# A change to a kernel

A Trainium2 kernel in raw Bass for eight cores. Each change is traced through the code before it is run; then its result is given, and at the end why.

## The inputs

From the reference program:

~~~python
kernel_name = 'mk_hybrid_d1_jaxref_r8_d0d799'
~~~

The reference program's inputs, by name, type and shape, before any split over the cores:

~~~text
L0_attn_a_x: float32 [4, 512, 256]
L0_attn_a_Wq_sem: float32 [128, 256]
L0_attn_a_Wk_sem: float32 [128, 256]
L0_attn_a_Wq_geo: float32 [128, 256]
L0_attn_a_Wk_geo: float32 [128, 256]
L0_attn_a_Wv: float32 [256, 256]
L0_attn_a_Wo: float32 [256, 256]
L0_attn_b_Wqg: float32 [256, 3072]
L0_attn_b_Wkv: float32 [256, 3072]
L0_attn_b_Wo: float32 [2048, 256]
L0_attn_b_ls_iaw: float32 [16]
L0_attn_b_ls_hws: float32 [16]
L0_ffn_w1: float32 [704, 256]
L0_ffn_w2: float32 [704, 256]
L0_ffn_w3: float32 [256, 704]
~~~

## The kernel

This version passes the check below. Parts that the changes do not touch are left out, as marked.

~~~python
from contextlib import ExitStack
import concourse.bass as bass
from concourse import mybir
F32 = mybir.dt.float32
F32R = mybir.dt.float32r
BF16 = mybir.dt.bfloat16
ALU = mybir.AluOpType
ACT = mybir.ActivationFunctionType
AX = mybir.AxisListType
P = 128
B, S, DM = 4, 512, 256
H = 16
NCORES = 8
HALVES = NCORES // B
OWN = S // HALVES
TB, TO = S // P, OWN // P
KD = DM // P
DH = 16
NG, GH = 4, 4
HALF = DH // 2
MROWS = 2
PIECE = 2
KROWS = 3 * DH
PIECES = H // PIECE
MASKED = -1e30
DK, DV = 64, 128
NPAIR = H // 2
PW = 2 * (DK + 2 * DV)
KC, VC, GC = 0, 2 * DK, 2 * DK + 2 * DV
QW = 2 * 2 * DK
FF = 704
NF = -(-FF // P)
FP = NF * P
LN_EPS, Q_EPS, NORM_EPS = 1e-5, 1e-8, 1e-12
def program(nc, x, consts, own, wqk, wv, wo_a, w12, w3, wb, wq, ls, out):
    ctx = ExitStack()
    with ctx:
        def sb(name, shape, dt=F32):
            return ctx.enter_context(nc.sbuf_tensor(name, shape, dt))
        def sem(name):
            return ctx.enter_context(nc.semaphore(name))
# ... lines 42 to 52 left out
        ident = sb("ident", [P, P])[:, :]
# ... lines 54 to 58 left out
        zero = sb("zero", [P, 1])
# ... lines 60 to 72 left out
        total = sb("total", [P, 3])
        thr = sb("thr", [P, 3, 3])
        mx = sb("mx", [P, PIECE * TB])
        m2 = sb("m2", [P, MROWS * PIECE * TB], F32R)
        mT = sb("mT", [MROWS * PIECE * TB, P])
        rden = sb("rden", [P, TB, GH])
        region = ExitStack()
        def sa(name, shape, dt=F32):
            return region.enter_context(nc.sbuf_tensor(name, shape, dt))
# ... lines 82 to 86 left out
        U = sa("U", [P, 2 * GH * 1280])
        PT = U[:, :].rearrange("p (b g c) -> p b g c", b=2, g=GH)
        wqk_raw, wv_raw, woa_raw = U[:, 0:1536], U[:, 1536:2048], U[:, 2048:2560]
        trig = U[:, 2560:3584].rearrange("p (i t) -> p i t", i=2)
        rot = U[:, 3584:5632].rearrange("p (u y t) -> p u y t", u=2, y=2)
        parts = U[:, 5632:9728].rearrange("p (g a t) -> p g a t", g=NG, a=2)
        vg = sa("vg", [P, TB, H, 2 * DH])
        OTs = sa("OTs", [P, 2, S])
        att = sa("att", [P, TB, DM])
        qs = sa("qs", [P, NG, GH, S], F32R)
        ks = sa("ks", [P, NG, GH, S], F32R)
        region.close()
        w_raw = [sb(f"w_raw{i}", [P, KD * PW + 2 * DM]) for i in range(2)]
        qw_raw = sb("qw_raw", [P, KD * QW])
# ... lines 101 to 126 left out
        bias = [sb(f"bias{i}", [P, TB, 2]) for i in range(2)]
# ... lines 128 to 138 left out
        psum = ctx.enter_context(nc.psum_tensor("psum", [P, 8 * 512], F32))
        bank = [psum[:, i * 512:(i + 1) * 512] for i in range(8)]
        x_in = [sem(f"x_in{h}") for h in range(2)]
        (ident_in, mask_in, ones_in, trig_in, wv_in, woa_in, ls_in, y_out) = (sem(n) for n in (
            "ident_in", "mask_in", "ones_in", "trig_in", "wv_in", "woa_in", "ls_in", "y_out"))
        wqk_in = [sem(f"wqk_in{k}") for k in range(KD)]
        ffn_in = [sem(f"ffn_in{w}") for w in range(3)]
        (half_set, warm_set, mask_zero, bf_const, qs_zero, trig_one, ks_warm, wq_zero, wa_hi, wa_lo) = (sem(n) for n in (
            "half_set", "warm_set", "mask_zero", "bf_const", "qs_zero", "trig_one", "ks_warm", "wq_zero", "wa_hi", "wa_lo"))
        wq_hi = [sem(f"wq_hi{k}") for k in range(KD)]
        wq_lo = [sem(f"wq_lo{k}") for k in range(KD)]
        (as_done, as_tot, tot_out, thr_set, below_set, wq_set) = (sem(n) for n in (
            "as_done", "as_tot", "tot_out", "thr_set", "below_set", "wq_set"))
        (ln_stats, ln_mv, ln_eps, ln_rstd, ln_xn, ln_tp, ln_hi, ln_lo) = (sem(n) for n in (
            "ln_stats", "ln_mv", "ln_eps", "ln_rstd", "ln_xn", "ln_tp", "ln_hi", "ln_lo"))
        (pj_mm, pj_t, pj_rot, pj_hi, pj_lo, v_mm, v_out, vg_pad, ks_ones) = (sem(n) for n in (
            "pj_mm", "pj_t", "pj_rot", "pj_hi", "pj_lo", "v_mm", "v_out", "vg_pad", "ks_ones"))
        stack_in = [sem(f"stack_in{g}") for g in range(NG)]
        (p1_mm, p1_red, m_split, m_tr, m_copied) = (sem(n) for n in (
            "p1_mm", "p1_red", "m_split", "m_tr", "m_copied"))
        m_in = [sem(f"m_in{q}") for q in range(PIECES)]
        wb_in = [sem(f"wb_in{i}") for i in range(2)]
        (p2_mm, p2_exp, pv_mm, ot_copied, ot_tr, den_inv, att_set, at_tr, at_hi, at_lo, oa_mm, x_a) = (sem(n) for n in (
            "p2_mm", "p2_exp", "pv_mm", "ot_copied", "ot_tr", "den_inv", "att_set", "at_tr", "at_hi", "at_lo", "oa_mm", "x_a"))
# ... lines 163 to 183 left out
        P2_AT = [0, 512, 1024, 896]
        OT_BANK, TR_BANK = 3, 7
        V_BANKS, OUT_BANKS = [2, 3], [4, 5]
        PJ_BANKS = ((2, 3), (4, 5), (6, 7), (0, 1))
        STEPS = NG * GH
        LAG = 4
        STACKED = 6 * 16
        PLAIN, SWAPPED = 0, 1
        def of_groups(w, k, kind, y):
            tiles = w[:, k * 1024:(k + 1) * 1024].rearrange("p (g i s y c) -> p g i s y c", g=NG, i=2, s=2, y=2)
            return tiles[:, :, kind, :, y, :]
        def wqk_of(k, m):
            return wqk_raw[:, k * 768:(k + 1) * 768].rearrange("p (s m g c) -> p m g s c", s=2, m=3, g=NG)[:, m]
        WQK = ((PLAIN, 0, 0), (PLAIN, 1, 1), (SWAPPED, 1, 2))
        DOWN_BANKS = [4, 7]
        V_AT, XB, YB, ZB = 0, 2, 3, 4
        SIM_BANKS = [5, 6]
        def out_bank(n):
            return ZB if n < H - 1 else XB
        AGG_BANKS = [7, 5]
        KSS_BANK, KSS_AT = 5, OWN
        NSS_BANK, NSS_AT = 7, OWN
        LN_TILES = (TB, TB, TB, TO)
        LN_BEFORE = (0, TB, 2 * TB, 3 * TB, 3 * TB + TO)
        OWN_BANK = 7
        LN_BANKS = ((0, 1), (5, 6), (5, 6), (5, 6))
        FFN_TOK = (S, OWN)
        def ln_rows(u):
            return xres if u < 3 else res
# ... lines 213 to 216 left out
            return range(n * h, n * (h + 1)), slice(n * P * h, n * P * (h + 1)), LN_BEFORE[u] + n * (h + 1)
        def wcols(w, k, c, n):
            return w[:, k * PW + c:k * PW + c + n]
        def stack_row(eng, g, s, slot, a):
            eng.dma_start((qs, ks)[s][slot * DH:(slot + 1) * DH, g, :, :].rearrange("p h t -> p (h t)").bitcast(F32),
                          parts[64 * s:64 * (s + 1), g, a]).then_inc(stack_in[g], 16)
        @block.sync
        def _(sp):
            for h in range(2):
                tiles = ln_half(0, h)[0]
                sp.dma_start(xres[:, tiles.start:tiles.stop, :],
                             x.rearrange("(t p) c -> p t c", p=P)[:, tiles.start:tiles.stop, :]).then_inc(x_in[h], 16)
            sp.dma_start(ident, consts[:, 0:P]).then_inc(ident_in, 16)
            for k in range(KD):
                sp.dma_start(wqk_raw[:, k * 768:(k + 1) * 768], wqk[k * P:(k + 1) * P, :]).then_inc(wqk_in[k], 16)
            sp.wait_ge(trig_one, 1)
            for r in (32, 96):
                sp.dma_start(trig[r:r + 32], consts[r:r + 32, 3 * P:3 * P + 2 * S].rearrange("p (i c) -> p i c", i=2)).then_inc(trig_in, 16)
            sp.dma_start(ones, consts[:, 2 * P:3 * P]).then_inc(ones_in, 16)
            sp.dma_start(wv_raw.rearrange("p (k c) -> p k c", k=KD),
                         wv.rearrange("(k p) c -> p k c", p=P)).then_inc(wv_in, 16)
            sp.wait_ge(mask_zero, 1)
            sp.dma_start(maskrow[:, S - P:S], consts[:, P:2 * P]).then_inc(mask_in, 16)
            sp.dma_start(woa_raw.rearrange("p (k c) -> p k c", k=KD),
                         wo_a.rearrange("(k p) c -> p k c", p=P)).then_inc(woa_in, 16)
            sp.wait_ge(ks_warm, 1)
            sp.wait_ge(ks_ones, 1)
            sp.wait_ge(qs_zero, 2)
            sp.dma_start(w12_raw[:, 0], w12[0].rearrange("(k p) f -> p k f", p=P)).then_inc(ffn_in[0], 16)
            sp.dma_start(w12_raw[:, 1], w12[1].rearrange("(k p) f -> p k f", p=P)).then_inc(ffn_in[1], 16)
            for g in range(NG):
                sp.wait_ge(pj_hi, g + 1)
                for s, slot in ((0, 0), (1, 1), (0, 2), (1, 0)):
                    stack_row(sp, g, s, slot, 0)
                sp.wait_ge(pj_lo, g + 1)
                for s, slot in ((0, 1), (1, 2)):
                    stack_row(sp, g, s, slot, 1)
            sp.dma_start(w3_raw, w3.rearrange("(f p) c -> p f c", p=P)).then_inc(ffn_in[2], 16)
            sp.dma_start(ls_sb[:, :, :], ls).then_inc(ls_in, 16)
            sp.dma_start(own_sb[:, :], own).then_inc(ls_in, 16)
            sp.dma_start(headsum[:, :], consts[:, 3 * P + 2 * S:3 * P + 2 * S + 2]).then_inc(ls_in, 16)
            sp.wait_ge(wq_set, 2)
            for p in range(NPAIR):
                if p == 1:
                    sp.wait_ge(wq_set, 3)
                if p >= 2:
                    sp.wait_ge(w_hi_set, 2 * (p - 1))
                    sp.wait_ge(w_lo_set, 4 * (p - 1))
                sp.dma_start(w_raw[p % 2][:, :], wb[p]).then_inc(wb_in[p % 2], 16)
                if p % 2 == 0:
                    if p:
                        sp.wait_ge(qw_hi_set, p // 2)
                        sp.wait_ge(qw_lo_set, p // 2)
                    else:
                        sp.wait_ge(wq_set, 3)
                    sp.dma_start(qw_raw[:, :], wq[p // 2]).then_inc(qw_in, 16)
            for t in range(TO):
                sp.wait_ge(x_f, 2 + t + 1)
                sp.dma_start(out[t * P:(t + 1) * P, :], res[:, t, :]).then_inc(y_out, 16)
            sp.wait_ge(y_out, TO * 16)
        @block.gpsimd
        def _(pool):
# ... lines 279 to 283 left out
            for k in range(KD):
                pool.memset(of_groups(big_hi, k, SWAPPED, 0).bitcast(F32), 0.0).then_inc(wq_zero, 1)
                pool.memset(of_groups(big_lo, k, SWAPPED, 0).bitcast(F32), 0.0).then_inc(wq_zero, 1)
            pool.memset(ks[:, 2:NG, :, :].bitcast(F32), 1.0).then_inc(ks_ones, 1)
            pool.wait_ge(half_set, 3)
            def ln_rstd_of(u):
                for h in range(2):
                    tiles, _, done = ln_half(u, h)
                    at = slice(tiles.start, tiles.stop)
                    pool.wait_ge(ln_mv, done)
                    pool.tensor_tensor(varied[:, at], mv[:, at, 1], eps[:, at], ALU.add).then_inc(ln_eps, 1)
                    pool.wait_ge(ln_eps, 2 * u + h + 1)
                    pool.tensor_tensor(rstd[:, at], varied[:, at], expo[:, at], ALU.pow).then_inc(ln_rstd, 1)
            ln_rstd_of(0)
            for i, (kind, y, m) in enumerate(WQK):
                pool.wait_ge(wq_hi[0], i + 1)
                pool.tensor_tensor(of_groups(big_lo, 0, kind, y), wqk_of(0, m), of_groups(big_hi, 0, kind, y).bitcast(F32),
                                   ALU.subtract).then_inc(wq_lo[0], 1)
# ... lines 302 to 314 left out
            pool.tensor_scalar(thr[:, 1, :], thr[:, 0, :], 0.5, None, ALU.mult).then_inc(thr_set, 1)
            pool.tensor_scalar(thr[:, 2, :], thr[:, 0, :], -0.5, None, ALU.mult).then_inc(thr_set, 1)
            pool.wait_ge(ls_in, 3 * 16)
            pool.wait_ge(ident_in, 16)
            for i in range(HALVES):
                pool.tensor_scalar(own_ident[:, i, :], ident, own_sb[:, i:i + 1], None, ALU.mult).then_inc(ident_set, 1)
            ln_rstd_of(1)
# ... lines 322 to 395 left out
        @block.scalar
        def _(act):
            act.preload_act_table(ACT.Exp)
            act.wait_ge(warm_set, 2)
            for i in range(2):
                act.activation(qs[:, 2 * i:2 * i + 2].rearrange("p k h t -> p (k h t)"), zero[:, :].broadcast_to([P, 2 * GH * S]),
                               ACT.Copy).then_inc(qs_zero, 1)
            act.wait_ge(wqk_in[0], 16)
            for kind, y, m in WQK:
                act.activation(of_groups(big_hi, 0, kind, y), wqk_of(0, m), ACT.Copy).then_inc(wq_hi[0], 1)
# ... lines 406 to 421 left out
            def sum_weights(w):
                act.wait_ge(ffn_in[w], 16)
                act.activation(quantized[w], raw[w], ACT.Abs, accum_out=asum[:, w:w + 1]).then_inc(as_done, 1)
            act.wait_ge(woa_in, 16)
            act.activation(woa_hi[:, :, :].rearrange("p k c -> p (k c)"), woa_raw, ACT.Copy).then_inc(wa_hi, 1)
            for g in range(NG):
                act.wait_ge(pj_rot, g + 1)
                act.activation(parts[:, g, 0].bitcast(F32R), rot[:, g % 2, 1], ACT.Copy).then_inc(pj_hi, 1)
                if g in (1, 2):
                    sum_weights(g - 1)
            def values_copied(i):
                act.wait_ge(v_mm, i + 1)
                act.activation(vg[:, 2 * i:2 * i + 2, :, 0:DH], bank[V_BANKS[i]].rearrange("p (t h d) -> p t h d", t=2, d=DH),
                               ACT.Copy).then_inc(v_out, 1)
            act.wait_ge(vg_pad, 2)
            values_copied(0)
            def max_out(q):
                k, g = divmod(PIECE * q, GH)
                act.wait_ge(m_tr, q + 1)
                if q >= 1:
                    act.wait_ge(m_in[q - 1], 16)
                act.activation(mT[:, :], bank[TR_BANK][0:MROWS * PIECE * TB, 0:P], ACT.Copy).then_inc(m_copied, 1)
                act.wait_ge(m_copied, q + 1)
                act.wait_ge(p1_red, 3 * PIECE * (q + 1))
                act.dma_start(qs[KROWS:KROWS + MROWS, k, g:g + PIECE, :].rearrange("p h t -> p (h t)").bitcast(F32),
                              mT[:, :]).then_inc(m_in[q], 16)
            def exps(u):
                k, g = divmod(u, GH)
                for j in range(3):
                    act.wait_ge(p2_mm, 3 * u + j + 1)
                    if g == 0 and j == 0:
                        if k >= 2:
                            act.wait_ge(pv_mm, k - 1)
                        elif k == 1:
                            for q in range(NG):
                                act.wait_ge(stack_in[q], STACKED)
                        else:
                            act.wait_ge(wa_lo, 2)
                            act.wait_ge(wq_lo[0], 3)
                            act.wait_ge(wq_lo[1], 3)
                            act.wait_ge(pj_lo, 4)
                    n = (512, 512, 256)[j]
                    act.activation(PT[:, k % 2, g, 512 * j:512 * j + n], bank[P2_BANKS[j][0]][:, 0:n], ACT.Exp,
                                   scale=float(DH) ** -0.5).then_inc(p2_exp, 1)
# ... lines 466 to 470 left out
            def attended_high(c):
                act.wait_ge(at_tr, c + 1)
                act.activation(xT_hi[:, c, :], bank[TR_BANK], ACT.Copy).then_inc(at_hi, 1)
            max_out(0)
            values_copied(1)
            for u in range(STEPS):
                exps(u)
                if u == 8:
                    sum_weights(2)
                if u == 12:
                    act.wait_ge(as_tot, 1)
                    act.activation(total[:, :], bank[4][:, 0:3], ACT.Copy).then_inc(tot_out, 1)
# ... lines 483 to 609 left out
        def _(dve):
# ... lines 611 to 633 left out
                                      hi[:, :, tokens].bitcast(F32), ALU.subtract).then_inc(ln_lo, 1)
            dve.memset(xT_lo[:, 0, :].bitcast(F32), 0.0).then_inc(warm_set, 1)
            dve.memset(zero[:, :], 0.0).then_inc(warm_set, 1)
            dve.memset(ks[:, 0:2, :, :].bitcast(F32), 1.0).then_inc(ks_warm, 1)
            for h in range(2):
                dve.wait_ge(x_in[h], 16)
                ln_stat(0, h)
# ... lines 641 to 644 left out
                dve.tensor_tensor(of_groups(big_lo, 1, kind, y), wqk_of(1, m), of_groups(big_hi, 1, kind, y).bitcast(F32),
                                  ALU.subtract).then_inc(wq_lo[1], 1)
            dve.wait_ge(trig_in, 2 * 16)
            for g in range(NG):
                plain, swapped = (bank[i] for i in PJ_BANKS[g])
                dve.wait_ge(pj_mm, 2 * g + 1)
                dve.tensor_tensor(rot[:, g % 2, 0], plain, trig[:, 0], ALU.mult).then_inc(pj_t, 1)
                dve.wait_ge(pj_mm, 2 * g + 2)
                dve.tensor_tensor(rot[:, g % 2, 1], swapped, trig[:, 1], ALU.mult).then_inc(pj_t, 1)
                dve.wait_ge(pj_t, 2 * g + 2)
                dve.tensor_tensor(rot[:, g % 2, 1], rot[:, g % 2, 1], rot[:, g % 2, 0], ALU.add).then_inc(pj_rot, 1)
                dve.wait_ge(pj_hi, g + 1)
                dve.tensor_tensor(parts[:, g, 1].bitcast(F32R), rot[:, g % 2, 1], parts[:, g, 0], ALU.subtract).then_inc(pj_lo, 1)
            def ternary(w):
                if w == 0:
                    dve.wait_ge(thr_set, 3)
# ... lines 661 to 676 left out
                        c += w
                    last.then_inc(p1_red, 1)
            def split_max(q):
                n = PIECE * TB
                dve.wait_ge(p1_red, 3 * PIECE * (q + 1))
                if q >= 1:
                    dve.wait_ge(m_tr, q)
                dve.tensor_tensor(m2[:, 0:n], zero[:, :].broadcast_to([P, n]), mx[:, :], ALU.subtract).then_inc(m_split, 1)
                dve.wait_ge(m_split, 2 * q + 1)
                dve.scalar_tensor_tensor(m2[:, n:2 * n], mx[:, :], -1.0, m2[:, 0:n].bitcast(F32), ALU.mult, ALU.subtract).then_inc(m_split, 1)
            def normalise(k):
                ot = bank[TR_BANK].rearrange("p (t g c) -> p t g c", t=TB, g=GH)
                dve.wait_ge(ot_tr, k + 1)
                if k >= 1:
                    dve.wait_ge(att_set, k)
                dve.reciprocal(rden[:, :, :], ot[:, :, :, DH:DH + 1].rearrange("p t g o -> p t (g o)")).then_inc(den_inv, 1)
                dve.wait_ge(den_inv, k + 1)
                dve.tensor_tensor(att[:, :, k * GH * DH:(k + 1) * GH * DH].rearrange("p t (g d) -> p t g d", g=GH), ot[:, :, :, 0:DH],
                                  rden[:, :, :].rearrange("p t (g o) -> p t g o", o=1).broadcast_to([P, TB, GH, DH]),
                                  ALU.mult).then_inc(att_set, 1)
            def attended_low(c):
                dve.wait_ge(at_hi, c + 1)
                dve.tensor_tensor(xT_lo[:, c, :], bank[TR_BANK], xT_hi[:, c, :].bitcast(F32), ALU.subtract).then_inc(at_lo, 1)
            dve.wait_ge(mask_in, 16)
            for n in range(STEPS):
                row_max(n)
                if n % PIECE == PIECE - 1:
                    split_max(n // PIECE)
                if n == 11:
                    normalise(0)
            normalise(1)
            ternary(0)
# ... lines 709 to 924 left out
        def _(pe):
# ... lines 926 to 936 left out
            def split_product(to, left, right):
                for i, (a, b) in enumerate(((0, 0), (0, 1), (1, 0))):
                    for k in range(KD):
                        last = pe.matmul(to, left(k)[a], right(k)[b], start=(i == 0 and k == 0), stop=(i == 2 and k == KD - 1))
                return last
# ... lines 942 to 946 left out
                    pe.matmul(bank[to], woa_hi[:, 0, 0:P], woa_hi[:, :, :].rearrange("p k c -> p (k c)"), start=True, stop=True)
            def warm_ones(n):
                for _ in range(n):
                    pe.matmul(bank[TR_BANK], ks[:, 0, 0, 0:P], ks[:, 0, 0, :], start=True, stop=True)
            pe.wait_ge(ks_warm, 1)
            pe.wait_ge(ident_in, 16)
            for h in range(2):
                ln_transpose_half(0, h)
                warm_ones(2 + 6 * h)
            def project_parts(g):
                def tile(kind, products):
                    to = bank[PJ_BANKS[g][kind]]
                    for i in products:
                        w, xt = ((big_hi, xT_hi), (big_hi, xT_lo), (big_lo, xT_hi))[i]
                        for k in range(KD):
                            c = k * 1024 + g * 256 + kind * P
                            last = pe.matmul(to, w[:, c:c + P], xt[:, k, :], start=(i == 0 and k == 0), stop=(i == 2 and k == KD - 1))
                    return last
                if g == 0:
                    pe.wait_ge(wq_zero, 2 * KD)
                    pe.wait_ge(ln_hi, 2)
                    for k in range(KD):
                        pe.wait_ge(wq_hi[k], 3)
                    tile(PLAIN, (0,))
                    tile(SWAPPED, (0,))
                    pe.wait_ge(ln_lo, 2)
                    tile(PLAIN, (1,))
                    tile(SWAPPED, (1,))
                    for k in range(KD):
                        pe.wait_ge(wq_lo[k], 3)
                    tile(PLAIN, (2,)).then_inc(pj_mm, 1)
                    tile(SWAPPED, (2,)).then_inc(pj_mm, 1)
                else:
                    tile(PLAIN, (0, 1, 2)).then_inc(pj_mm, 1)
                    tile(SWAPPED, (0, 1, 2)).then_inc(pj_mm, 1)
            for g in range(NG):
                project_parts(g)
            def project_tokens(i):
                if i == 0:
                    pe.wait_ge(pj_t, 2)
                    pe.wait_ge(wa_lo, 1)
                for t in (2 * i, 2 * i + 1):
                    last = split_product(bank[V_BANKS[i]][:, (t % 2) * DM:(t % 2 + 1) * DM],
                                         lambda k: (xT_hi[:, k, t * P:(t + 1) * P], xT_lo[:, k, t * P:(t + 1) * P]),
                                         lambda k: (wv_hi[:, k, :], wv_lo[:, k, :]))
                last.then_inc(v_mm, 1)
            project_tokens(0)
            def scores1(n):
                k, g = divmod(n, GH)
                if g == 0:
                    pe.wait_ge(stack_in[k], STACKED)
                if n == 0:
                    pe.wait_ge(pj_t, 6)
                for j, (to, its) in enumerate(P1_BANKS):
                    if n:
                        pe.wait_ge(p1_red, 3 * n + j - 2)
                    to, c = bank[to], 0
                    for it in its:
                        last = pe.matmul(to[:, c:c + (it + 1) * P], qs[:, k, g, it * P:(it + 1) * P],
                                         ks[:, k, g, 0:(it + 1) * P], start=True, stop=True)
                        c += (it + 1) * P
                    last.then_inc(p1_mm, 1)
            def scores2(u):
                k, g = divmod(u, GH)
                if u % PIECE == 0:
                    pe.wait_ge(m_in[u // PIECE], 16)
                    if u == 0:
                        pe.wait_ge(bf_const, 2)
                        pe.wait_ge(v_out, 1)
                        pe.wait_ge(pj_t, 2 * NG)
                for j, (to, jts) in enumerate(P2_BANKS):
                    if u:
                        pe.wait_ge(p2_exp, 3 * u + j - 2)
                    to, c = bank[to], 0
                    for jt in jts:
                        w = S - jt * P
                        pe.matmul(to[:, c:c + w], ks[:, k, g, jt * P:(jt + 1) * P], qs[:, k, g, jt * P:S],
                                  start=(c == 0), stop=False, skip_group_check=True)
                        c += w
                    n = len(jts)
                    diagonals = to[:, 0:P] if n == 1 else to.rearrange("p (b c) -> p b c", c=P)[:, 0:4:3, :]
                    pe.matmul(diagonals, mask_b[:, :], ident_b[:, :] if n == 1 else ident_b[:, :].rearrange(
                        "p (o c) -> p o c", o=1).broadcast_to([P, 2, P]), start=False, stop=True,
                              skip_group_check=True).then_inc(p2_mm, 1)
# ... lines 1031 to 1044 left out
            def transpose_max(q):
                pe.wait_ge(m_split, 2 * q + 2)
                if q == 0:
                    pe.wait_ge(pj_t, 6)
                else:
                    pe.wait_ge(m_copied, q)
                if q >= 5:
                    pe.wait_ge(att_set, 1 if q < 7 else 2)
                pe.transpose(bank[TR_BANK][0:MROWS * PIECE * TB, 0:P], m2[:, :].bitcast(F32), ident).then_inc(m_tr, 1)
            def transpose_values(k):
                pe.wait_ge(ot_copied, k + 1)
                pe.wait_ge(m_copied, (5, 7, 8, 8)[k])
                if k >= 1:
                    pe.wait_ge(att_set, k)
                if k >= 2:
                    pe.wait_ge(at_lo, k // 2)
                for t in range(TB):
                    last = pe.transpose(bank[TR_BANK][:, t * P:(t + 1) * P], OTs[:, k % 2, t * P:(t + 1) * P], ident)
                last.then_inc(ot_tr, 1)
            def transpose_attended(c):
                pe.wait_ge(att_set, 2 * c + 2)
                for t in range(TB):
                    last = pe.transpose(bank[TR_BANK][:, t * P:(t + 1) * P], att[:, t, c * P:(c + 1) * P], ident)
                last.then_inc(at_tr, 1)
            for n in range(STEPS + LAG + 2):
                if n in (12, 16, 20):
                    transpose_values(n // GH - 3)
                if n < STEPS:
                    scores1(n)
                if n == 3:
                    project_tokens(1)
                if n == STEPS:
                    pe.wait_ge(as_done, 3)
                    pe.wait_ge(p1_red, 3 * STEPS)
                    pe.matmul(bank[4][:, 0:3], ones, asum[:, :], start=True, stop=True).then_inc(as_tot, 1)
                if 0 <= n - LAG < STEPS:
                    scores2(n - LAG)
                if n >= 2 and n % 2 == 0 and n // 2 <= PIECES:
                    transpose_max(n // 2 - 1)
                if n >= 8 and n % GH == 0:
                    values(n // GH - 2, 0)
# ... lines 1086 to 1337 left out
def kernel(**inputs):
# ... lines 1339 to 1343 left out
    args = {k: nc.dram_tensor("in_" + k, v.shape, mybir.dt.from_np(v.dtype), kind="ExternalInput").ap() for k, v in cores[0].items()}
    out = nc.dram_tensor("out_x", (OWN, DM), F32, kind="ExternalOutput").ap()
# ... lines 1346 to 1349 left out
~~~

## The check

Each version is built for the chip and then run in the instruction-level simulator with its race detector on. The run must end, and the outputs must be finite and agree with the reference within bounds. A version can fail by a data race, a semaphore race, a deadlock, NaN or inf, wrong values, a read of memory that it has not written, or a refusal by the build. The simulator fills memory that was never written with NaN and refuses most reads of bytes that still belong to an earlier tile.

## Change 1, to the kernel above

~~~diff
--- before.py
+++ after.py
@@ -20,7 +20,7 @@
 HALF = DH // 2
 MROWS = 2
 PIECE = 2
-KROWS = 3 * DH
+KROWS = 6 * DH
 PIECES = H // PIECE
 MASKED = -1e30
 DK, DV = 64, 128
@@ -73,8 +73,8 @@
         total = sb("total", [P, 3])
         thr = sb("thr", [P, 3, 3])
         mx = sb("mx", [P, PIECE * TB])
-        m2 = sb("m2", [P, MROWS * PIECE * TB], F32R)
-        mT = sb("mT", [MROWS * PIECE * TB, P])
+        ident_r = sb("ident_r", [P, P], F32R)
+        kones = sb("kones", [P, PIECE])
         rden = sb("rden", [P, TB, GH])
         region = ExitStack()
         def sa(name, shape, dt=F32):
@@ -89,12 +89,15 @@
         wqk_raw, wv_raw, woa_raw = U[:, 0:1536], U[:, 1536:2048], U[:, 2048:2560]
         trig = U[:, 2560:3584].rearrange("p (i t) -> p i t", i=2)
         rot = U[:, 3584:5632].rearrange("p (u y t) -> p u y t", u=2, y=2)
-        parts = U[:, 5632:9728].rearrange("p (g a t) -> p g a t", g=NG, a=2)
         vg = sa("vg", [P, TB, H, 2 * DH])
         OTs = sa("OTs", [P, 2, S])
         att = sa("att", [P, TB, DM])
-        qs = sa("qs", [P, NG, GH, S], F32R)
-        ks = sa("ks", [P, NG, GH, S], F32R)
+        qs = sa("qs", [P, PIECES, S], F32R)
+        ks = sa("ks", [P, H, S], F32R)
+        sel = sa("sel", [P, 2, 6, P], F32R)
+        sel_q, sel_k = sel[:, :, 0:2, :], sel[:, :, 2:6, :]
+        m2 = sa("m2", [P, TB, P], F32R)
+        parts = sa("parts", [P, 3, 2, S], F32R)
         region.close()
         w_raw = [sb(f"w_raw{i}", [P, KD * PW + 2 * DM]) for i in range(2)]
         qw_raw = sb("qw_raw", [P, KD * QW])
@@ -143,20 +146,20 @@
             "ident_in", "mask_in", "ones_in", "trig_in", "wv_in", "woa_in", "ls_in", "y_out"))
         wqk_in = [sem(f"wqk_in{k}") for k in range(KD)]
         ffn_in = [sem(f"ffn_in{w}") for w in range(3)]
-        (half_set, warm_set, mask_zero, bf_const, qs_zero, trig_one, ks_warm, wq_zero, wa_hi, wa_lo) = (sem(n) for n in (
-            "half_set", "warm_set", "mask_zero", "bf_const", "qs_zero", "trig_one", "ks_warm", "wq_zero", "wa_hi", "wa_lo"))
+        (half_set, warm_set, mask_zero, bf_const, m2_zero, trig_one, warm_one, wq_zero, wa_hi, wa_lo) = (sem(n) for n in (
+            "half_set", "warm_set", "mask_zero", "bf_const", "m2_zero", "trig_one", "warm_one", "wq_zero", "wa_hi", "wa_lo"))
+        (sel_zero, sel_set, sel_mm, sel_act, sel_dve) = (sem(n) for n in (
+            "sel_zero", "sel_set", "sel_mm", "sel_act", "sel_dve"))
         wq_hi = [sem(f"wq_hi{k}") for k in range(KD)]
         wq_lo = [sem(f"wq_lo{k}") for k in range(KD)]
         (as_done, as_tot, tot_out, thr_set, below_set, wq_set) = (sem(n) for n in (
             "as_done", "as_tot", "tot_out", "thr_set", "below_set", "wq_set"))
         (ln_stats, ln_mv, ln_eps, ln_rstd, ln_xn, ln_tp, ln_hi, ln_lo) = (sem(n) for n in (
             "ln_stats", "ln_mv", "ln_eps", "ln_rstd", "ln_xn", "ln_tp", "ln_hi", "ln_lo"))
-        (pj_mm, pj_t, pj_rot, pj_hi, pj_lo, v_mm, v_out, vg_pad, ks_ones) = (sem(n) for n in (
-            "pj_mm", "pj_t", "pj_rot", "pj_hi", "pj_lo", "v_mm", "v_out", "vg_pad", "ks_ones"))
-        stack_in = [sem(f"stack_in{g}") for g in range(NG)]
+        (pj_mm, pj_t, pj_rot, pj_hi, pj_lo, v_mm, v_out, vg_pad) = (sem(n) for n in (
+            "pj_mm", "pj_t", "pj_rot", "pj_hi", "pj_lo", "v_mm", "v_out", "vg_pad"))
         (p1_mm, p1_red, m_split, m_tr, m_copied) = (sem(n) for n in (
             "p1_mm", "p1_red", "m_split", "m_tr", "m_copied"))
-        m_in = [sem(f"m_in{q}") for q in range(PIECES)]
         wb_in = [sem(f"wb_in{i}") for i in range(2)]
         (p2_mm, p2_exp, pv_mm, ot_copied, ot_tr, den_inv, att_set, at_tr, at_hi, at_lo, oa_mm, x_a) = (sem(n) for n in (
             "p2_mm", "p2_exp", "pv_mm", "ot_copied", "ot_tr", "den_inv", "att_set", "at_tr", "at_hi", "at_lo", "oa_mm", "x_a"))
@@ -184,10 +187,12 @@
         P2_AT = [0, 512, 1024, 896]
         OT_BANK, TR_BANK = 3, 7
         V_BANKS, OUT_BANKS = [2, 3], [4, 5]
-        PJ_BANKS = ((2, 3), (4, 5), (6, 7), (0, 1))
+        PJ_BANKS = ((2, 3), (4, 5), (6, 7), (2, 3))
+        TILES = 6
+        SEL_BANKS = ((0, 1, 2, 3, 0, 1), (0, 1, 7, 0, 1, 7), (0, 1, 7, 0, 1, 7), (0, 1, 3, 0, 1, 3))
+        SEL_ON_DVE = 5
         STEPS = NG * GH
         LAG = 4
-        STACKED = 6 * 16
         PLAIN, SWAPPED = 0, 1
         def of_groups(w, k, kind, y):
             tiles = w[:, k * 1024:(k + 1) * 1024].rearrange("p (g i s y c) -> p g i s y c", g=NG, i=2, s=2, y=2)
@@ -217,9 +222,11 @@
             return range(n * h, n * (h + 1)), slice(n * P * h, n * P * (h + 1)), LN_BEFORE[u] + n * (h + 1)
         def wcols(w, k, c, n):
             return w[:, k * PW + c:k * PW + c + n]
-        def stack_row(eng, g, s, slot, a):
-            eng.dma_start((qs, ks)[s][slot * DH:(slot + 1) * DH, g, :, :].rearrange("p h t -> p (h t)").bitcast(F32),
-                          parts[64 * s:64 * (s + 1), g, a]).then_inc(stack_in[g], 16)
+        def stacked(n, eng):
+            g, i = divmod(n, TILES)
+            eng.wait_ge(sel_act, g * (TILES - 1) + min(i, SEL_ON_DVE))
+            if g:
+                eng.wait_ge(sel_dve, g)
         @block.sync
         def _(sp):
             for h in range(2):
@@ -239,18 +246,8 @@
             sp.dma_start(maskrow[:, S - P:S], consts[:, P:2 * P]).then_inc(mask_in, 16)
             sp.dma_start(woa_raw.rearrange("p (k c) -> p k c", k=KD),
                          wo_a.rearrange("(k p) c -> p k c", p=P)).then_inc(woa_in, 16)
-            sp.wait_ge(ks_warm, 1)
-            sp.wait_ge(ks_ones, 1)
-            sp.wait_ge(qs_zero, 2)
             sp.dma_start(w12_raw[:, 0], w12[0].rearrange("(k p) f -> p k f", p=P)).then_inc(ffn_in[0], 16)
             sp.dma_start(w12_raw[:, 1], w12[1].rearrange("(k p) f -> p k f", p=P)).then_inc(ffn_in[1], 16)
-            for g in range(NG):
-                sp.wait_ge(pj_hi, g + 1)
-                for s, slot in ((0, 0), (1, 1), (0, 2), (1, 0)):
-                    stack_row(sp, g, s, slot, 0)
-                sp.wait_ge(pj_lo, g + 1)
-                for s, slot in ((0, 1), (1, 2)):
-                    stack_row(sp, g, s, slot, 1)
             sp.dma_start(w3_raw, w3.rearrange("(f p) c -> p f c", p=P)).then_inc(ffn_in[2], 16)
             sp.dma_start(ls_sb[:, :, :], ls).then_inc(ls_in, 16)
             sp.dma_start(own_sb[:, :], own).then_inc(ls_in, 16)
@@ -284,7 +281,7 @@
             for k in range(KD):
                 pool.memset(of_groups(big_hi, k, SWAPPED, 0).bitcast(F32), 0.0).then_inc(wq_zero, 1)
                 pool.memset(of_groups(big_lo, k, SWAPPED, 0).bitcast(F32), 0.0).then_inc(wq_zero, 1)
-            pool.memset(ks[:, 2:NG, :, :].bitcast(F32), 1.0).then_inc(ks_ones, 1)
+            pool.memset(sel[:, :, :, :].bitcast(F32), 0.0).then_inc(sel_zero, 1)
             pool.wait_ge(half_set, 3)
             def ln_rstd_of(u):
                 for h in range(2):
@@ -295,6 +292,21 @@
                     pool.wait_ge(ln_eps, 2 * u + h + 1)
                     pool.tensor_tensor(rstd[:, at], varied[:, at], expo[:, at], ALU.pow).then_inc(ln_rstd, 1)
             ln_rstd_of(0)
+            rows = ident.rearrange("p (s i c h) -> p s c h i", s=2, c=2, h=2)
+            def slot(left, at):
+                return left[:, :, at * 2 * DH:(at + 1) * 2 * DH]
+            pool.wait_ge(ident_in, 16)
+            pool.wait_ge(sel_zero, 1)
+            for part, at in ((0, 0), (0, 1), (1, 2)):
+                pool.tensor_scalar(slot(sel_q[:, part], at).rearrange("p c (h i) -> p c h i", h=2), rows[:, 0],
+                                   1.0, None, ALU.mult).then_inc(sel_set, 1)
+            for part, at in ((0, 0), (1, 1), (0, 2)):
+                for hh in range(2):
+                    pool.tensor_scalar(slot(sel_k[:, part].rearrange("p (c h) m -> p h c m", h=2)[:, hh], at)[:, :, hh * DH:(hh + 1) * DH],
+                                       rows[:, 1, :, hh, :], 1.0, None, ALU.mult).then_inc(sel_set, 1)
+            pool.tensor_scalar(ident_r[:, :], ident, 1.0, None, ALU.mult).then_inc(sel_set, 1)
+            pool.tensor_tensor(kones[:, :], ident[:, KROWS:KROWS + PIECE], ident[:, KROWS + PIECE:KROWS + 2 * PIECE],
+                               ALU.add).then_inc(sel_set, 1)
             for i, (kind, y, m) in enumerate(WQK):
                 pool.wait_ge(wq_hi[0], i + 1)
                 pool.tensor_tensor(of_groups(big_lo, 0, kind, y), wqk_of(0, m), of_groups(big_hi, 0, kind, y).bitcast(F32),
@@ -315,7 +327,6 @@
             pool.tensor_scalar(thr[:, 1, :], thr[:, 0, :], 0.5, None, ALU.mult).then_inc(thr_set, 1)
             pool.tensor_scalar(thr[:, 2, :], thr[:, 0, :], -0.5, None, ALU.mult).then_inc(thr_set, 1)
             pool.wait_ge(ls_in, 3 * 16)
-            pool.wait_ge(ident_in, 16)
             for i in range(HALVES):
                 pool.tensor_scalar(own_ident[:, i, :], ident, own_sb[:, i:i + 1], None, ALU.mult).then_inc(ident_set, 1)
             ln_rstd_of(1)
@@ -396,10 +407,6 @@
         @block.scalar
         def _(act):
             act.preload_act_table(ACT.Exp)
-            act.wait_ge(warm_set, 2)
-            for i in range(2):
-                act.activation(qs[:, 2 * i:2 * i + 2].rearrange("p k h t -> p (k h t)"), zero[:, :].broadcast_to([P, 2 * GH * S]),
-                               ACT.Copy).then_inc(qs_zero, 1)
             act.wait_ge(wqk_in[0], 16)
             for kind, y, m in WQK:
                 act.activation(of_groups(big_hi, 0, kind, y), wqk_of(0, m), ACT.Copy).then_inc(wq_hi[0], 1)
@@ -424,27 +431,40 @@
                 act.activation(quantized[w], raw[w], ACT.Abs, accum_out=asum[:, w:w + 1]).then_inc(as_done, 1)
             act.wait_ge(woa_in, 16)
             act.activation(woa_hi[:, :, :].rearrange("p k c -> p (k c)"), woa_raw, ACT.Copy).then_inc(wa_hi, 1)
-            for g in range(NG):
+            def parts_high(g):
                 act.wait_ge(pj_rot, g + 1)
-                act.activation(parts[:, g, 0].bitcast(F32R), rot[:, g % 2, 1], ACT.Copy).then_inc(pj_hi, 1)
-                if g in (1, 2):
-                    sum_weights(g - 1)
+                if g == 3:
+                    act.wait_ge(sel_mm, TILES)
+                act.activation(parts[:, g % 3, 0], rot[:, g % 2, 1], ACT.Copy).then_inc(pj_hi, 1)
+            def stack(g, first, n):
+                for i in range(first, first + n):
+                    act.wait_ge(sel_mm, TILES * g + i + 1)
+                    pair, r = divmod(i, 3)
+                    src = bank[SEL_BANKS[g][i]]
+                    if r:
+                        act.activation(ks[:, GH * g + 2 * pair + r - 1, :], src, ACT.Identity, bias=kones[:, r - 1:r]).then_inc(sel_act, 1)
+                    else:
+                        act.activation(qs[:, 2 * g + pair, :], src, ACT.Copy).then_inc(sel_act, 1)
             def values_copied(i):
                 act.wait_ge(v_mm, i + 1)
                 act.activation(vg[:, 2 * i:2 * i + 2, :, 0:DH], bank[V_BANKS[i]].rearrange("p (t h d) -> p t h d", t=2, d=DH),
                                ACT.Copy).then_inc(v_out, 1)
+            def max_out(q):
+                act.wait_ge(m_tr, q + 1)
+                act.wait_ge(p1_red, 3 * PIECE * (q + 1))
+                act.activation(qs[KROWS:KROWS + 2 * MROWS, q, :], bank[TR_BANK][KROWS:KROWS + 2 * MROWS, :], ACT.Copy).then_inc(m_copied, 1)
+            parts_high(0)
+            act.wait_ge(sel_set, 11)
+            parts_high(1)
+            parts_high(2)
+            stack(0, 0, 5)
+            parts_high(3)
+            stack(1, 0, 5)
+            stack(2, 0, 5)
             act.wait_ge(vg_pad, 2)
+            max_out(0)
             values_copied(0)
-            def max_out(q):
-                k, g = divmod(PIECE * q, GH)
-                act.wait_ge(m_tr, q + 1)
-                if q >= 1:
-                    act.wait_ge(m_in[q - 1], 16)
-                act.activation(mT[:, :], bank[TR_BANK][0:MROWS * PIECE * TB, 0:P], ACT.Copy).then_inc(m_copied, 1)
-                act.wait_ge(m_copied, q + 1)
-                act.wait_ge(p1_red, 3 * PIECE * (q + 1))
-                act.dma_start(qs[KROWS:KROWS + MROWS, k, g:g + PIECE, :].rearrange("p h t -> p (h t)").bitcast(F32),
-                              mT[:, :]).then_inc(m_in[q], 16)
+            stack(3, 0, 5)
             def exps(u):
                 k, g = divmod(u, GH)
                 for j in range(3):
@@ -453,13 +473,12 @@
                         if k >= 2:
                             act.wait_ge(pv_mm, k - 1)
                         elif k == 1:
-                            for q in range(NG):
-                                act.wait_ge(stack_in[q], STACKED)
+                            act.wait_ge(sel_mm, NG * TILES)
                         else:
                             act.wait_ge(wa_lo, 2)
                             act.wait_ge(wq_lo[0], 3)
                             act.wait_ge(wq_lo[1], 3)
-                            act.wait_ge(pj_lo, 4)
+                            act.wait_ge(pj_lo, NG)
                     n = (512, 512, 256)[j]
                     act.activation(PT[:, k % 2, g, 512 * j:512 * j + n], bank[P2_BANKS[j][0]][:, 0:n], ACT.Exp,
                                    scale=float(DH) ** -0.5).then_inc(p2_exp, 1)
@@ -471,12 +490,12 @@
             def attended_high(c):
                 act.wait_ge(at_tr, c + 1)
                 act.activation(xT_hi[:, c, :], bank[TR_BANK], ACT.Copy).then_inc(at_hi, 1)
-            max_out(0)
-            values_copied(1)
             for u in range(STEPS):
                 exps(u)
-                if u == 8:
-                    sum_weights(2)
+                if u == 0:
+                    values_copied(1)
+                if u in (3, 5, 8):
+                    sum_weights((3, 5, 8).index(u))
                 if u == 12:
                     act.wait_ge(as_tot, 1)
                     act.activation(total[:, :], bank[4][:, 0:3], ACT.Copy).then_inc(tot_out, 1)
@@ -634,7 +653,8 @@
                                       hi[:, :, tokens].bitcast(F32), ALU.subtract).then_inc(ln_lo, 1)
             dve.memset(xT_lo[:, 0, :].bitcast(F32), 0.0).then_inc(warm_set, 1)
             dve.memset(zero[:, :], 0.0).then_inc(warm_set, 1)
-            dve.memset(ks[:, 0:2, :, :].bitcast(F32), 1.0).then_inc(ks_warm, 1)
+            dve.memset(qs[:, 0, :].bitcast(F32), 1.0).then_inc(warm_one, 1)
+            dve.memset(m2[:, :, :].bitcast(F32), 0.0).then_inc(m2_zero, 1)
             for h in range(2):
                 dve.wait_ge(x_in[h], 16)
                 ln_stat(0, h)
@@ -645,16 +665,24 @@
                 dve.tensor_tensor(of_groups(big_lo, 1, kind, y), wqk_of(1, m), of_groups(big_hi, 1, kind, y).bitcast(F32),
                                   ALU.subtract).then_inc(wq_lo[1], 1)
             dve.wait_ge(trig_in, 2 * 16)
-            for g in range(NG):
+            def rotate_low(g):
+                dve.wait_ge(pj_hi, g + 1)
+                dve.tensor_tensor(parts[:, g % 3, 1], rot[:, g % 2, 1], parts[:, g % 3, 0].bitcast(F32), ALU.subtract).then_inc(pj_lo, 1)
+            def rotate(g):
                 plain, swapped = (bank[i] for i in PJ_BANKS[g])
                 dve.wait_ge(pj_mm, 2 * g + 1)
                 dve.tensor_tensor(rot[:, g % 2, 0], plain, trig[:, 0], ALU.mult).then_inc(pj_t, 1)
+                if g:
+                    rotate_low(g - 1)
                 dve.wait_ge(pj_mm, 2 * g + 2)
                 dve.tensor_tensor(rot[:, g % 2, 1], swapped, trig[:, 1], ALU.mult).then_inc(pj_t, 1)
                 dve.wait_ge(pj_t, 2 * g + 2)
                 dve.tensor_tensor(rot[:, g % 2, 1], rot[:, g % 2, 1], rot[:, g % 2, 0], ALU.add).then_inc(pj_rot, 1)
-                dve.wait_ge(pj_hi, g + 1)
-                dve.tensor_tensor(parts[:, g, 1].bitcast(F32R), rot[:, g % 2, 1], parts[:, g, 0], ALU.subtract).then_inc(pj_lo, 1)
+            def stack_last(g):
+                if g == 0:
+                    dve.wait_ge(sel_set, 11)
+                dve.wait_ge(sel_mm, TILES * (g + 1))
+                dve.tensor_scalar(ks[:, GH * (g + 1) - 1, :], bank[SEL_BANKS[g][SEL_ON_DVE]], kones[:, 1:2], None, ALU.add).then_inc(sel_dve, 1)
             def ternary(w):
                 if w == 0:
                     dve.wait_ge(thr_set, 3)
@@ -677,13 +705,17 @@
                         c += w
                     last.then_inc(p1_red, 1)
             def split_max(q):
-                n = PIECE * TB
+                rows = m2[:, :, KROWS:KROWS + 2 * MROWS].rearrange("p t (r h) -> p r h t", r=MROWS)
+                found = mx[:, :].rearrange("p (h t) -> p h t", h=PIECE)
                 dve.wait_ge(p1_red, 3 * PIECE * (q + 1))
                 if q >= 1:
                     dve.wait_ge(m_tr, q)
-                dve.tensor_tensor(m2[:, 0:n], zero[:, :].broadcast_to([P, n]), mx[:, :], ALU.subtract).then_inc(m_split, 1)
+                else:
+                    dve.wait_ge(m2_zero, 1)
+                dve.tensor_tensor(rows[:, 0], zero[:, :].rearrange("p (o u) -> p o u", o=1).broadcast_to([P, PIECE, TB]),
+                                  found, ALU.subtract).then_inc(m_split, 1)
                 dve.wait_ge(m_split, 2 * q + 1)
-                dve.scalar_tensor_tensor(m2[:, n:2 * n], mx[:, :], -1.0, m2[:, 0:n].bitcast(F32), ALU.mult, ALU.subtract).then_inc(m_split, 1)
+                dve.scalar_tensor_tensor(rows[:, 1], found, -1.0, rows[:, 0].bitcast(F32), ALU.mult, ALU.subtract).then_inc(m_split, 1)
             def normalise(k):
                 ot = bank[TR_BANK].rearrange("p (t g c) -> p t g c", t=TB, g=GH)
                 dve.wait_ge(ot_tr, k + 1)
@@ -697,11 +729,20 @@
             def attended_low(c):
                 dve.wait_ge(at_hi, c + 1)
                 dve.tensor_tensor(xT_lo[:, c, :], bank[TR_BANK], xT_hi[:, c, :].bitcast(F32), ALU.subtract).then_inc(at_lo, 1)
+            rotate(0)
+            rotate(1)
+            rotate(2)
+            stack_last(0)
+            rotate(3)
+            rotate_low(3)
+            stack_last(1)
             dve.wait_ge(mask_in, 16)
             for n in range(STEPS):
                 row_max(n)
                 if n % PIECE == PIECE - 1:
                     split_max(n // PIECE)
+                if n in (1, 3):
+                    stack_last((n + 3) // 2)
                 if n == 11:
                     normalise(0)
             normalise(1)
@@ -947,8 +988,8 @@
                     pe.matmul(bank[to], woa_hi[:, 0, 0:P], woa_hi[:, :, :].rearrange("p k c -> p (k c)"), start=True, stop=True)
             def warm_ones(n):
                 for _ in range(n):
-                    pe.matmul(bank[TR_BANK], ks[:, 0, 0, 0:P], ks[:, 0, 0, :], start=True, stop=True)
-            pe.wait_ge(ks_warm, 1)
+                    pe.matmul(bank[TR_BANK], qs[:, 0, 0:P], qs[:, 0, :], start=True, stop=True)
+            pe.wait_ge(warm_one, 1)
             pe.wait_ge(ident_in, 16)
             for h in range(2):
                 ln_transpose_half(0, h)
@@ -962,6 +1003,8 @@
                             c = k * 1024 + g * 256 + kind * P
                             last = pe.matmul(to, w[:, c:c + P], xt[:, k, :], start=(i == 0 and k == 0), stop=(i == 2 and k == KD - 1))
                     return last
+                if g == 3:
+                    stacked(4, pe)
                 if g == 0:
                     pe.wait_ge(wq_zero, 2 * KD)
                     pe.wait_ge(ln_hi, 2)
@@ -979,22 +1022,48 @@
                 else:
                     tile(PLAIN, (0, 1, 2)).then_inc(pj_mm, 1)
                     tile(SWAPPED, (0, 1, 2)).then_inc(pj_mm, 1)
-            for g in range(NG):
-                project_parts(g)
             def project_tokens(i):
                 if i == 0:
-                    pe.wait_ge(pj_t, 2)
+                    pe.wait_ge(pj_t, 2 * NG)
                     pe.wait_ge(wa_lo, 1)
+                else:
+                    stacked(NG * TILES, pe)
                 for t in (2 * i, 2 * i + 1):
                     last = split_product(bank[V_BANKS[i]][:, (t % 2) * DM:(t % 2 + 1) * DM],
                                          lambda k: (xT_hi[:, k, t * P:(t + 1) * P], xT_lo[:, k, t * P:(t + 1) * P]),
                                          lambda k: (wv_hi[:, k, :], wv_lo[:, k, :]))
                 last.then_inc(v_mm, 1)
-            project_tokens(0)
+            def select(g):
+                for i, to in enumerate(SEL_BANKS[g]):
+                    pair, r = divmod(i, 3)
+                    if i == 0:
+                        pe.wait_ge(pj_hi, g + 1)
+                        pe.wait_ge(pj_lo, g + 1)
+                    if g == 0:
+                        if i == 0:
+                            pe.wait_ge(sel_set, 11)
+                        if i == 2:
+                            pe.wait_ge(pj_t, 2)
+                        if i >= 4:
+                            pe.wait_ge(sel_act, i - 3)
+                    elif g == 3 and i % 3 == 2:
+                        if i == 2:
+                            pe.wait_ge(pj_t, 2 * NG)
+                        else:
+                            stacked(TILES * g + i - 2, pe)
+                    elif i == 2 and g == 1:
+                        pe.wait_ge(pj_t, 6)
+                    elif i < 2 and g == 1:
+                        stacked(TILES + i - 1, pe)
+                    else:
+                        stacked(TILES * g + i - 2, pe)
+                    left = [sel[:, part, 2 + 2 * pair + r - 1 if r else pair, :] for part in range(2)]
+                    for part in range(2):
+                        last = pe.matmul(bank[to], left[part], parts[:, g % 3, part], start=(part == 0), stop=(part == 1))
+                    last.then_inc(sel_mm, 1)
             def scores1(n):
                 k, g = divmod(n, GH)
-                if g == 0:
-                    pe.wait_ge(stack_in[k], STACKED)
+                stacked(TILES * k + 3 * (g // 2) + g % 2 + 2, pe)
                 if n == 0:
                     pe.wait_ge(pj_t, 6)
                 for j, (to, its) in enumerate(P1_BANKS):
@@ -1002,25 +1071,24 @@
                         pe.wait_ge(p1_red, 3 * n + j - 2)
                     to, c = bank[to], 0
                     for it in its:
-                        last = pe.matmul(to[:, c:c + (it + 1) * P], qs[:, k, g, it * P:(it + 1) * P],
-                                         ks[:, k, g, 0:(it + 1) * P], start=True, stop=True)
+                        last = pe.matmul(to[:, c:c + (it + 1) * P], qs[:, n // PIECE, it * P:(it + 1) * P],
+                                         ks[:, n, 0:(it + 1) * P], start=True, stop=True)
                         c += (it + 1) * P
                     last.then_inc(p1_mm, 1)
             def scores2(u):
-                k, g = divmod(u, GH)
                 if u % PIECE == 0:
-                    pe.wait_ge(m_in[u // PIECE], 16)
+                    pe.wait_ge(m_copied, u // PIECE + 1)
                     if u == 0:
                         pe.wait_ge(bf_const, 2)
                         pe.wait_ge(v_out, 1)
-                        pe.wait_ge(pj_t, 2 * NG)
+                        stacked(NG * TILES, pe)
                 for j, (to, jts) in enumerate(P2_BANKS):
                     if u:
                         pe.wait_ge(p2_exp, 3 * u + j - 2)
                     to, c = bank[to], 0
                     for jt in jts:
                         w = S - jt * P
-                        pe.matmul(to[:, c:c + w], ks[:, k, g, jt * P:(jt + 1) * P], qs[:, k, g, jt * P:S],
+                        pe.matmul(to[:, c:c + w], ks[:, u, jt * P:(jt + 1) * P], qs[:, u // PIECE, jt * P:S],
                                   start=(c == 0), stop=False, skip_group_check=True)
                         c += w
                     n = len(jts)
@@ -1045,12 +1113,14 @@
             def transpose_max(q):
                 pe.wait_ge(m_split, 2 * q + 2)
                 if q == 0:
-                    pe.wait_ge(pj_t, 6)
+                    stacked(3 * TILES, pe)
                 else:
                     pe.wait_ge(m_copied, q)
                 if q >= 5:
                     pe.wait_ge(att_set, 1 if q < 7 else 2)
-                pe.transpose(bank[TR_BANK][0:MROWS * PIECE * TB, 0:P], m2[:, :].bitcast(F32), ident).then_inc(m_tr, 1)
+                for t in range(TB):
+                    last = pe.matmul(bank[TR_BANK][:, t * P:(t + 1) * P], m2[:, t, :], ident_r[:, :], start=True, stop=True)
+                last.then_inc(m_tr, 1)
             def transpose_values(k):
                 pe.wait_ge(ot_copied, k + 1)
                 pe.wait_ge(m_copied, (5, 7, 8, 8)[k])
@@ -1066,20 +1136,33 @@
                 for t in range(TB):
                     last = pe.transpose(bank[TR_BANK][:, t * P:(t + 1) * P], att[:, t, c * P:(c + 1) * P], ident)
                 last.then_inc(at_tr, 1)
-            for n in range(STEPS + LAG + 2):
+            for g in range(3):
+                project_parts(g)
+            select(0)
+            project_parts(3)
+            select(1)
+            scores1(0)
+            scores1(1)
+            select(2)
+            scores1(2)
+            transpose_max(0)
+            project_tokens(0)
+            scores1(3)
+            select(3)
+            for n in range(4, STEPS + LAG + 2):
                 if n in (12, 16, 20):
                     transpose_values(n // GH - 3)
                 if n < STEPS:
                     scores1(n)
-                if n == 3:
-                    project_tokens(1)
                 if n == STEPS:
                     pe.wait_ge(as_done, 3)
                     pe.wait_ge(p1_red, 3 * STEPS)
                     pe.matmul(bank[4][:, 0:3], ones, asum[:, :], start=True, stop=True).then_inc(as_tot, 1)
                 if 0 <= n - LAG < STEPS:
                     scores2(n - LAG)
-                if n >= 2 and n % 2 == 0 and n // 2 <= PIECES:
+                if n == 5:
+                    project_tokens(1)
+                if n % 2 == 0 and n // 2 <= PIECES:
                     transpose_max(n // 2 - 1)
                 if n >= 8 and n % GH == 0:
                     values(n // GH - 2, 0)
~~~

### Trace

1. The diff, in order.
 - `KROWS` goes 48 to 96. `m2` (16 columns) and `mT` leave; `ident_r`, `kones` arrive.
 - `parts` leaves `U` for its own ring of 3. `qs` is [P,8,512], `ks` is [P,16,512]; `sel` and a wider `m2` are added.
 - Semaphores: `m2_zero`, `warm_one`, `sel_zero/set/mm/act/dve` in; `stack_in`, `m_in`, `qs_zero`, `ks_ones`, `ks_warm` out.
 - `PJ_BANKS[3]` becomes (2,3); `SEL_BANKS` and `stacked` are new.
 - SP loses the stacking DMAs. Pool builds `sel`, `ident_r`, `kones`. ACT and DVE evacuate selected tiles. `max_out` becomes one copy. PE gets `select` and a new opening order.

2. Space. The region was 40960+8192+4096+4096+32768+32768 = 122880 B for the printed tensors. It is now 57344+16384+32768+6144+2048+12288 = 126976 B, 4096 more. Lines 42-52, 54-58, 60-72, 82-86, 101-126 and 128-138 are left out, so no total can be formed.

3. Does the selection build the same rows? The old DMA took 64 source rows as 16 rows of four heads, so row = 64s+4i+head. `"p (s i c h) -> p s c h i"` gives 64s+4i+2c+h, head = 2c+h. Q slots are hi, hi, lo; K slots hi, lo, hi, at columns 0-31, 32-63, 64-95. The products are hh, h·l, l·h, as before. K for head hh fills only its 16 columns of each slot, so the partner head of the pair in `qs` meets zeros. `left` index 2+2·pair+r-1 and destination 4g+2·pair+r-1 agree.

4. The maximum rows. `m2[:, :, 96:100]` as (r h) puts head h at 96+h (high) and 98+h (low). `kones` is `ident[:,96:98]+ident[:,98:100]`: column 0 is one at rows 96 and 98, column 1 at 97 and 99. These match. `mx` as (h t) agrees with the old partition order of `mT`. In pass one the `qs` rows 96-99 are zero because `sel` columns 96-127 were zeroed; `max_out` waits `p1_red` 6(q+1) before changing them. Identity products of F32R values are exact, and zeroed columns keep bank 7 finite.

5. Is `sel_set` 11 reachable? 3 Q writes + 6 K writes + `ident_r` + `kones` = 11. Pool waits `ident_in` and `sel_zero` first, so its overwrites of the memset are ordered. ACT, DVE and PE each wait 11 before reading. The write shapes are [P,2,2,16] and [P,2,16], matching `rows`.

6. The rotate chain. DVE `rotate(0)`, then `rotate(1)` with `rotate_low(0)` waiting `pj_hi` 1. ACT gives it in `parts_high(0)` from `pj_rot` 1. `rotate(2)` overwrites `rot[:,0]` after `pj_hi` 2, so ACT's read for g=0 is over. ACT does `parts_high(2)` before `stack(0)`, and PE has issued `project_parts(2)` before `select(0)`: no circle. `parts_high(3)` reuses slot 0 after `sel_mm` 6, all reads by `select(0)`; `rotate_low(3)` follows through `pj_hi` 4.

7. Banks, `select(0)`: banks 0,1 were layer-norm banks, freed by `ln_hi`/`ln_lo` 2 on PE. Tiles 2,3 in banks 2,3 wait `pj_t` 2. Tile 4 waits `sel_act` 1, tile 5 `sel_act` 2. `project_parts(3)` writes banks 2,3 after `stacked(4)`, `sel_act` 4: tiles 0-3 read.
 `select(1)`: tile 0 needs `sel_act` 5; tile 1 `sel_dve` 1 (bank 1 was DVE's); tile 2 bank 7 needs `pj_t` 6; tiles 3,4,5 need `sel_act` 6,7,8.
 `select(2)`: tile 0 `sel_act` 9, tile 1 `sel_act` 10, tile 2 `sel_dve` 2.
 `select(3)`: `sel_act` 14, 15, then bank 3 with `pj_t` 8; tile 5 waits `stacked(21)`, `sel_act` 18, the read of tile 2. Every reuse has its reader waited for.

8. Can the interleaved scores lock up? PE `scores1(0)` needs `sel_act` 2. DVE reaches `row_max(0)` after `stack_last(1)` (`sel_mm` 12, `select(1)` precedes). `select(2)` follows `scores1(1)`; DVE after `row_max(1)` does `split_max(0)` and `stack_last(2)` on `sel_mm` 18. `scores1(2)` wants `p1_red` 4..6, given by `row_max(1)`. `transpose_max(0)` wants `m_split` 2, `sel_act` 15, `sel_dve` 3. ACT finishes `stack(2)` before `max_out(0)`. `project_tokens(0)` comes next on PE and feeds `values_copied(0)`. `scores1(3)` feeds `row_max(3)`, then `split_max(1)` on `m_tr` 1 and `stack_last(3)` on `sel_mm` 24 from `select(3)`. This advances.

9. Steady loop. n=4: `scores1(4)` needs `sel_act` 7; `scores2(0)` needs `m_copied` 1, `v_out` 1, `sel_act` 20, `sel_dve` 4; `transpose_max(1)` follows. n=5: `scores2(1)` needs `exps(0)` only, then `project_tokens(1)` releases `values_copied(1)`, placed after `exps(0)`. Later calls of `max_out` lie in the left-out lines from 483 on, near `exps`; their inputs come from PE no later than before. Last trips: `scores1(15)` wants `stacked(24)`; `transpose_max(7)` at n=16 wants `att_set` 2 after `transpose_values(1)`. Sums of weights at u=3, 5, 8 finish before `exps(12)`, while PE wants `as_done` 3 at n=16, before `scores2(12)`.

10. Bank 7 is now written in full by the maximum transposes. `transpose_max(q)` waits `m_copied` q, and from q=5 also `att_set`; `transpose_values(0)` waits `m_copied` 5, the copies of q=0..4. `m2` is rewritten only after `m_tr` q. Could `PT` hit live data? For k=0 floats 0-5119 cover `rot`, last read by `rotate_low(3)`, and ACT waits `pj_lo` 4. `parts` no longer lies there.

11. Warm-up: `qs[:,0]` is set and signalled by `warm_one`; ACT overwrites it only after `sel_mm` 1, behind the warm matmuls on PE, which complete in order. `zero` is now read only on DVE in the printed lines, after DVE's wait for `p1_red`, which DVE instructions issued after its memset raise.

12. Operand legality: ACT reads PSUM partitions 96-99 and writes SBUF at the same quadrant. DVE's `tensor_scalar` has one PSUM tensor and one pointer scalar, within the one-PSUM-input limit in the Trainium skill's "PSUM — Partial Sum Buffer". Pool touches only SBUF. Each `start=True` column block of the transpose is a single product, so clearing bank bits loses nothing. `Identity` with an SBUF bias is an ordinary ACTIVATE.

13. Weighing: no fault follows from the printed lines. The riskiest access is `project_parts(3)` into banks 2 and 3, just used by `select(0)`; `stacked(4, pe)`, meaning `sel_act` 4, closes it. What remains open is the unseen space total and the overlay of tensors allocated after `region.close()`. The forecast is a pass.

Verdict before the run: it passes the check (chance of passing: 80 in 100).

### Result

The version passed the check. It also gave the right result on a Trainium2 chip.

## Why change 1 passed

A near version failed with a data race:

~~~text
PsumBankConflict: PSUM bank conflict (core 0): PE WRITE(psum) and the earlier Activation READ(psum) both use PSUM bank 0, partitions 0-31, and nothing orders them: the earlier instruction is Activation instruction #37 and engine PE is only synchronized with Activation instructions through #36.
Prior Instruction I-454 : ACT Activation wait:S[sel_mm]>=22 out=[dt.float32r@qs_set+3584:[[4096, 128], [1, 512]]] in=[dt.float32@psum_set:[[4096, 128], [1, 512]], 0, 1, 0] func=ActivationFunctionType.Copy  update:S[sel_act]++1
[cut]
~~~

From that version to this one:

~~~diff
--- before.py
+++ after.py
@@ -1082,5 +1082,5 @@
                         pe.wait_ge(bf_const, 2)
                         pe.wait_ge(v_out, 1)
-                        pe.wait_ge(pj_t, 2 * NG)
+                        stacked(NG * TILES, pe)
                 for j, (to, jts) in enumerate(P2_BANKS):
                     if u:
~~~

The easiest place to break is the hand-over of the selection banks to the second score pass. `SEL_BANKS[3]` puts the fourth tile of `select(3)` in bank 0, and ACT copies it to `qs[:, 7, :]`. `select(3)` itself waits at most `stacked(21, pe)`, which means `sel_act` 18.

In `scores2(0)` the passing version has `stacked(NG * TILES, pe)`, that is `sel_act` 20 and `sel_dve` 4, so every evacuation is finished. The near version had `pe.wait_ge(pj_t, 2 * NG)` there. That wait suited the old `PJ_BANKS`, whose last pair was (0, 1). It says nothing about copies of the tiles of `select(3)`.

The message shows the gap. I-454 waits `sel_mm` >= 22 = 18 + 3 + 1 and writes `qs_set+3584`, with 3584 = 7 * 512, so it is that bank 0 copy, `sel_act` 19. PE is synchronized only through #36, the copy before it, `sel_act` 18. The part of the message that would print the PE writer is cut and `P2_BANKS` is left out, but only the wait in `scores2(0)` differs and adding it removed the race, so the writer is a PE instruction issued after that wait.

The deciding rule is in the PSUM skill page and the message alike: two engines on one bank and quadrant need an order.

The trace in hindsight. The forecast was right. Step 7 recounted the waits inside `select` correctly, and step 9 quoted the deciding one, "`sel_act` 20, `sel_dve` 4", without linking it to the banks.

Step 6: "`rotate(2)` overwrites `rot[:,0]` after `pj_hi` 2". Its plain half is written after only `pj_hi` 1; the swapped half, which ACT reads, follows `pj_hi` 2.

Step 10: "floats 0-5119 cover `rot`, last read by `rotate_low(3)`". `rot` runs to 5631, and `rotate_low(3)` reads 5120-5631, which belongs to the second half of `PT`. `pj_lo` 4 orders both.

Step 13 names `project_parts(3)` as the riskiest access; the run points to `scores2(0)`.

Steps 2 and 9 rested on left-out lines; the pass settles the space and the `max_out` placement.

To carry over. When a change gives a PSUM bank a new last reader, recount the wait in front of the next phase's first write to that bank against that reader's semaphore. A wait kept from the bank's former user may already be met while the new copy is still running.
